# A change to a kernel

A Trainium2 kernel in Tile. Each change is traced through the code before it is run; then its result is given, and at the end why.

## The inputs

From the reference program:

~~~python
kernel_name = 'mk_prb_d1_jaxref_r4_2cd30c'
def setup_inputs(seed: int=0):
    np.random.seed(seed)
    _w = jnp.asarray
    def _L0_attn_setup():
        import jax, jax.numpy as jnp
        import numpy as np
        NUM_HEADS = 16
        HIDDEN = 256
        HEAD_DIM = HIDDEN // NUM_HEADS
        B, L = (1, 512)
        key = jax.random.key(seed)
        ks = jax.random.split(key, 5)
        scale = 1.0 / np.sqrt(HIDDEN)
        x = jax.random.normal(ks[0], (B, L, HIDDEN), dtype=jnp.float32)
        Wq = jax.random.normal(ks[1], (HIDDEN, HIDDEN), dtype=jnp.float32) * scale
        Wk = jax.random.normal(ks[2], (HIDDEN, HIDDEN), dtype=jnp.float32) * scale
        Wv = jax.random.normal(ks[3], (HIDDEN, HIDDEN), dtype=jnp.float32) * scale
        Wo = jax.random.normal(ks[4], (HIDDEN, HIDDEN), dtype=jnp.float32) * scale
        return {'x': x, 'Wq': Wq, 'Wk': Wk, 'Wv': Wv, 'Wo': Wo}
    _L0_attn_in = _L0_attn_setup()
    def _L0_ffn_setup():
        import jax, jax.numpy as jnp
        import numpy as np
        B, S, H, I, E, TOP_K = (1, 512, 256, 512, 8, 2)
        key = jax.random.key(seed)
        ks = jax.random.split(key, 6)
        x = jax.random.normal(ks[0], (B, S, H), dtype=jnp.float32)
        Wr = jax.random.normal(ks[1], (H, E), dtype=jnp.float32) * (1.0 / np.sqrt(H))
        br = jnp.zeros((E,), dtype=jnp.float32)
        W1 = jax.random.normal(ks[2], (E, H, I), dtype=jnp.float32) * (1.0 / np.sqrt(H))
        W3 = jax.random.normal(ks[3], (E, H, I), dtype=jnp.float32) * (1.0 / np.sqrt(H))
        W2 = jax.random.normal(ks[4], (E, I, H), dtype=jnp.float32) * (1.0 / np.sqrt(I))
        return {'x': x, 'Wr': Wr, 'br': br, 'W1': W1, 'W3': W3, 'W2': W2}
    _L0_ffn_in = _L0_ffn_setup()
    _d = {'L0_attn_x': _L0_attn_in['x'], 'L0_attn_Wq': _L0_attn_in['Wq'], 'L0_attn_Wk': _L0_attn_in['Wk'], 'L0_attn_Wv': _L0_attn_in['Wv'], 'L0_attn_Wo': _L0_attn_in['Wo'], 'L0_ffn_Wr': _L0_ffn_in['Wr'], 'L0_ffn_br': _L0_ffn_in['br'], 'L0_ffn_W1': _L0_ffn_in['W1'], 'L0_ffn_W3': _L0_ffn_in['W3'], 'L0_ffn_W2': _L0_ffn_in['W2']}
    _x0 = _d['L0_attn_x']
    _d['L0_attn_x'] = jax.random.normal(jax.random.fold_in(jax.random.key(seed), 1), (8, 1024, 256), dtype=_x0.dtype)
    del _x0
    return _d
~~~

## The kernel

This version passes the check below. Parts that the changes do not touch are left out, as marked.

~~~python
from contextlib import ExitStack
import concourse.bass as bass
import concourse.tile as tile
from concourse import mybir
from concourse._compat import with_exitstack
from concourse.masks import make_identity
F32 = mybir.dt.float32
I32 = mybir.dt.int32
BF16 = mybir.dt.bfloat16
U16 = mybir.dt.uint16
AF = mybir.ActivationFunctionType
ALU = mybir.AluOpType
AX = mybir.AxisListType
P = 128
HEADS = 16
HD = 16
HALF = P // HD
# ... lines 18 to 21 left out
def tile_attention_moe(
    ctx: ExitStack,
    tc: tile.TileContext,
    x: bass.AP,
    wqT: bass.AP,
    wkT: bass.AP,
    wvT: bass.AP,
    woT: bass.AP,
    wr: bass.AP,
    br: bass.AP,
    w1: bass.AP,
    w3: bass.AP,
    w2: bass.AP,
    out: bass.AP,
):
    nc = tc.nc
    B, L, H = x.shape
    E, _, I = w1.shape
    KC = H // P
    IC = I // P
    TB = 512
    NCH = TB // P
    N = B * L
    NBLK = N // TB
    BLK_PER_SEQ = L // TB
    NT = N // P
    NS = 2 * NT
    assert NS == P
    NF = NS + E - 1
    FB = 4
    FT = FB * NCH
    N1 = (2 * FT * P - E * (P - 1) + P - 1) // P
    N2 = NF - N1
    NR = 3
    NM = NF - NR
    assert N2 <= P and N1 <= 32 and 2 * FT * N1 + 32 <= KC * TB
# ... lines 58 to 64 stand in the diff
    dram = ctx.enter_context(tc.tile_pool(name="dram", bufs=1, space=bass.MemoryType.DRAM))
    one = ctx.enter_context(tc.tile_pool(name="one", bufs=1))
    two = ctx.enter_context(tc.tile_pool(name="two", bufs=2))
    three = ctx.enter_context(tc.tile_pool(name="three", bufs=3))
    masked = ctx.enter_context(tc.tile_pool(name="masked", bufs=6))
    ps_mm = ctx.enter_context(tc.tile_pool(name="ps_mm", bufs=4, space=bass.MemoryType.PSUM))
    ps_y = ctx.enter_context(tc.tile_pool(name="ps_y", bufs=2, space=bass.MemoryType.PSUM))
    ps_t = ctx.enter_context(tc.tile_pool(name="ps_t", bufs=2, space=bass.MemoryType.PSUM))
    f_one = ctx.enter_context(tc.tile_pool(name="f_one", bufs=1))
    f_two = ctx.enter_context(tc.tile_pool(name="f_two", bufs=2))
# ... lines 75 to 77 left out
    e_one = early.enter_context(tc.tile_pool(name="e_one", bufs=1))
    e_two = early.enter_context(tc.tile_pool(name="e_two", bufs=2))
    acc_d = dram.tile([FT * P, H], F32, name="acc_d")
    xnT_d = dram.tile([NBLK, P, KC * TB], F32, name="xnT_d")
    tab_d = [
        dram.tile([n, 3], F32, name=f"tab{b}_d") for b, n in enumerate((2 * FT * P, 1 + NS * P))
    ]
    acc_f = acc_d.rearrange("(t c p) h -> t p c h", p=P, c=NCH)
    x_rows = x.flatten_outer_dims()
    out_rows = out.flatten_outer_dims()
    in_order = tc.keep_in_program_order
# ... lines 89 to 98 stand in the diff
    wq_sb = const.tile([P, KC, H], F32, name="wq_sb")
    wkv_sb = const.tile([P, KC, 2, H], F32, name="wkv_sb")
    wo_sb = const.tile([P, KC, H], F32, name="wo_sb")
    wr_sb = const.tile([P, KC, 32], F32, name="wr_sb")
    br_sb = const.tile([P, E], F32, name="br_sb")
    nc.vector.memset(wr_sb, 0.0)
    in_order(nc.sync.dma_start(out=wr_sb[:, :, 0:E], in_=wr.rearrange("(k p) e -> p k e", p=P)))
    in_order(nc.sync.dma_start(out=br_sb, in_=br.partition_broadcast(P)))
    in_order(nc.sync.dma_start(out=wq_sb, in_=wqT.rearrange("(k p) o -> p k o", p=P)))
    for a, w in enumerate((wkT, wvT)):
        in_order(
            nc.sync.dma_start(out=wkv_sb[:, :, a, :], in_=w.rearrange("(k p) o -> p k o", p=P))
        )
    w2_sb = const.tile([P, E * IC * H], F32, name="w2_sb")
    for t in range(FB, FB + 2):
        load_x(t, nc.sync)
    ident = const.tile([P, P], F32, name="ident")
    make_identity(nc, ident)
    causal = const.tile([P, P], F32, name="causal")
    nc.gpsimd.memset(causal, 1.0)
    nc.gpsimd.affine_select(
        out=causal, in_=causal, pattern=[[1, P]], compare_op=ALU.is_ge,
        fill=0.0, base=0, channel_multiplier=-1,
    )
    before = const.tile([P, P], F32, name="before")
    nc.gpsimd.memset(before, 1.0)
    nc.gpsimd.affine_select(
        out=before, in_=before, pattern=[[1, P]], compare_op=ALU.is_ge,
        fill=0.0, base=-1, channel_multiplier=-1,
    )
    ones = const.tile([P, P], F32, name="ones")
    nc.gpsimd.memset(ones, 1.0)
    own = const.tile([P, HALF], F32, name="own")
    nc.gpsimd.memset(own, 1.0)
    nc.gpsimd.affine_select(
        out=own, in_=own, pattern=[[-HD, HALF]], compare_op=ALU.is_ge,
        fill=0.0, base=0, channel_multiplier=1,
    )
    nc.gpsimd.affine_select(
        out=own, in_=own, pattern=[[HD, HALF]], compare_op=ALU.is_ge,
# ... lines 139 to 147 left out
    cols = iota("cols", P, 1, 0, 0)
# ... lines 149 to 151 left out
    tab = f_one.tile([P, NS, 3], F32, name="tab")
    number1 = const.tile([P, 2 * FT], F32, name="number1")
    nc.gpsimd.iota(
        number1, pattern=[[1, 2 * FT]], base=1, channel_multiplier=2 * FT,
        allow_small_or_imprecise_dtypes=True,
    )
    from_end = iota("from_end", NT, 1, -NT, 0)
    count = f_one.tile([P, E, 1], F32, name="count")
# ... lines 160 to 163 left out
    from_last = const.tile([P, FT], F32, name="from_last")
    nc.gpsimd.iota(
        from_last, pattern=[[-1, FT]], base=-1 - FT, channel_multiplier=-2 * FT,
        allow_small_or_imprecise_dtypes=True,
    )
    warm = const.tile([P, 1], F32, name="warm")
# ... lines 170 to 174 left out
    def small_constants():
        nc.vector.tensor_reduce(
            fold, ident.rearrange("p (g r) -> p r g", r=32), op=ALU.add, axis=AX.X
        )
        yield
        nc.vector.tensor_reduce(
            par, own.rearrange("p (r a) -> p a r", a=2), op=ALU.add, axis=AX.X
        )
        yield
        nc.vector.tensor_copy(
            heads.rearrange("p (h d) -> p h d", d=HD),
            own.unsqueeze(2).to_broadcast([P, HALF, HD]),
# ... lines 187 to 200 stand in the diff
    turned = {}
    turned_first = []
    kept = {}
    def first_moments(t):
        less, rstd = (tab[:, t * NCH : (t + 1) * NCH, w] for w in (1, 2))
        st = f_two.tile([P, NCH, 6], F32, tag="st", name="st")
        mv = f_two.tile([P, NCH, 2], F32, tag="mv", name="mv")
        for c in range(NCH + 1):
            if c < NCH:
# ... lines 210 to 216 stand in the diff
        nc.gpsimd.tensor_tensor(rstd, v, neg_half, ALU.pow)
        yield
        nc.vector.scalar_tensor_tensor(less, mv[:, :, 0], -1.0, rstd, ALU.mult, ALU.mult)
        yield
    def moments(t, n):
        def small(name, *shape, dtype=F32):
            return f_two.tile([P, n * NCH, *shape], dtype, tag=name, name=name)
        less, rstd = (tab[:, t * NCH : (t + n) * NCH, w] for w in (1, 2))
        st = small("st", 6)
        mv = small("mv", 2)
        for c in range(n * NCH):
            nc.vector.bn_stats(st[:, c, :], xbs[t + c // NCH][:, c % NCH, :])
            nc.vector.bn_aggr(mv[:, c, :], st[:, c, :])
        v = small("v")
        nc.vector.tensor_scalar(v, mv[:, :, 1], EPS_NORM, None, ALU.add)
        half = small("half")
        nc.vector.tensor_scalar(half, v, -0.5, None, ALU.mult)
        bits = small("bits", dtype=I32)
        nc.vector.tensor_scalar(bits, v.bitcast(I32), 1, None, ALU.arith_shift_right)
        nc.vector.tensor_scalar(bits, bits, -1.0, float(0x5F3759DF), ALU.mult, ALU.add)
        y = bits.bitcast(F32)
        for i in range(4):
            sq = small("sq")
            nc.vector.tensor_tensor(sq, y, y, ALU.mult)
            nc.vector.tensor_tensor(sq, sq, half, ALU.mult)
            y_new = small(f"y{i % 2}") if i < 3 else rstd
            nc.vector.scalar_tensor_tensor(y_new, sq, 1.5, y, ALU.add, ALU.mult)
            y = y_new
        yield
        nc.vector.scalar_tensor_tensor(less, mv[:, :, 0], -1.0, rstd, ALU.mult, ALU.mult)
        yield
    def normalise(t):
        xb = xbs.pop(t)
        less, rstd = (tab[:, t * NCH : (t + 1) * NCH, w] for w in (1, 2))
        for c in range(NCH):
            if t < FB and (c % 2 == 0 or t == FB - 1):
                nc.vector.tensor_scalar(
                    xb[:, c, :], xb[:, c, :], rstd[:, c : c + 1], less[:, c : c + 1],
                    ALU.mult, ALU.add,
                )
            else:
                nc.scalar.activation(
                    xb[:, c, :], xb[:, c, :], AF.Identity, bias=less[:, c : c + 1],
                    scale=rstd[:, c : c + 1],
                )
        scaled[t] = xb
    def turn(t):
# ... lines 264 to 268 left out
        for k in range(KC):
            tp = ps_t.tile([P, TB], F32, tag="t", name="tp")
            for c in range(NCH):
                done = nc.tensor.transpose(
                    tp[:, bass.ts(c, P)], xn[:, c, bass.ts(k, P)], ident
                )
                if t == FB + 1:
                    in_order(done)
            nc.scalar.copy(xnT[:, k, :], tp)
# ... lines 278 to 280 left out
        elif t <= FB:
# ... lines 282 to 284 left out
    def logits(t):
        xnT = turned[t]
        lg_ps = ps_y.tile([P, P], F32, tag="y", name="lg_ps")
        for k in range(KC):
            for c in range(NCH):
                nc.tensor.matmul(
                    lg_ps[32 * c : 32 * c + 32, :], lhsT=wr_sb[:, k, :],
                    rhs=xnT[:, k, bass.ts(c, P)], start=(k == 0), stop=(k == KC - 1),
                    skip_group_check=True,
                )
        return lg_ps
    def add_logits(t, n, tp):
        a = t % ROUND
        if a == 0:
            lgs[t] = f_two.tile([P, ROUND * NCH, E], F32, tag="lg_all", name="lg_all")
        nc.vector.tensor_tensor(
            lgs[t - a][:, a * NCH : (a + n) * NCH, :],
            tp.rearrange("p (c e) -> p c e", e=32)[:, :, 0:E],
            br_sb.unsqueeze(1).to_broadcast([P, n * NCH, E]), ALU.add,
        )
    def logits_turned(t):
        lgT = f_two.tile([P, P], F32, tag="lgT", name="lgT")
        nc.scalar.copy(lgT, logits(t))
        tp = ps_y.tile([P, P], F32, tag="y", name="lg_t")
        nc.tensor.transpose(tp, lgT, ident)
# ... lines 310 to 317 stand in the diff
        n = (b - a) * NCH
        tiles = slice(a * NCH, b * NCH)
        def work(name, *shape):
            return f_three.tile([P, *shape], F32, tag=f"w{len(shape)}", name=name)
        desc_b = desc.unsqueeze(1).to_broadcast([P, n, E])
        lg = lgs.pop(a)
        hits = f_one.tile([P, 2, n, E], F32, tag="hits", name="hits")
        best = []
        for j in range(2):
            best.append(f_two.tile([P, n], F32, tag=f"best{j}", name="best"))
            nc.vector.tensor_reduce(best[j], lg, op=ALU.max, axis=AX.X)
            same = work("same", n, E)
            nc.vector.tensor_tensor(
                same, lg, best[j].unsqueeze(2).to_broadcast([P, n, E]), ALU.is_equal
            )
            nc.vector.tensor_tensor(same, same, desc_b, ALU.mult)
            first = work("first", n)
            nc.vector.tensor_reduce(first, same, op=ALU.max, axis=AX.X)
            nc.vector.tensor_tensor(
                hits[:, j], desc_b, first.unsqueeze(2).to_broadcast([P, n, E]), ALU.is_equal
            )
            if j == 0:
                rest = work("rest", n, E)
                nc.vector.scalar_tensor_tensor(
                    rest.rearrange("p t e -> p (t e)"),
                    hits[:, 0].rearrange("p t e -> p (t e)"), -3.0e38,
                    lg.rearrange("p t e -> p (t e)"), ALU.mult, ALU.add,
                )
                lg = rest
        diff = f_two.tile([P, n], F32, tag="diff", name="diff")
        nc.vector.tensor_tensor(diff, best[1], best[0], ALU.subtract)
        nc.scalar.activation(diff, diff, AF.Exp)
        both = f_one.tile([P, E, n], F32, tag="both", name="both")
# ... lines 351 to 356 stand in the diff
            nc.vector.tensor_copy(reset, new[:, :, 0:n])
        run = f_one.tile([P, E, n], F32, tag="run", name="run")
        nc.vector.tensor_tensor_scan(
            run.rearrange("p e t -> p (e t)"), reset.rearrange("p e t -> p (e t)"),
            both.rearrange("p e t -> p (e t)"), 0.0, ALU.mult, ALU.add,
        )
        cnt_ps = ps_y.tile([P, E * n + E], F32, tag="y", name="cnt_ps")
        for m, what in ((upto_neg, both), (ones, run)):
            counted = nc.tensor.matmul(
                cnt_ps[:, 0 : E * n], lhsT=m, rhs=what.rearrange("p e t -> p (e t)"),
                start=(m is upto_neg), stop=(m is ones),
            )
            if a > 0:
                in_order(counted)
# ... lines 371 to 376 stand in the diff
            pos, cnt_ps[:, 0 : E * n].rearrange("p (e t) -> p e t", e=E),
            count.to_broadcast([P, E, n]), ALU.add,
        )
        nc.vector.tensor_tensor(count[:, :, 0], cnt_ps[:, E * n :], count[:, :, 0], ALU.add)
        mine = f_one.tile([P, 2, n, E], F32, tag="mine4", name="mine")
        nc.vector.tensor_tensor(
            mine, pos.rearrange("p e t -> p t e").unsqueeze(1).to_broadcast([P, 2, n, E]), hits,
            ALU.mult,
# ... lines 385 to 398 stand in the diff
            without, both, -1.0, from_end[:, tiles].unsqueeze(1).to_broadcast([P, E, n]),
            ALU.add, ALU.mult,
        )
        if a == 0:
            nc.vector.tensor_reduce(free, without, op=ALU.max, axis=AX.X)
        else:
            most = work("most", E)
            nc.vector.tensor_reduce(most, without, op=ALU.max, axis=AX.X)
            nc.vector.tensor_tensor(free, free, most, ALU.max)
        for t in range(a, b):
            del turned[t]
        yield
    def other_tokens(short):
        at_0 = f_one.tile([P, E], F32, name="at_0")
        nc.vector.tensor_scalar(at_0, free, ident[:, 0:1], None, ALU.mult)
        at_0_ps = ps_y.tile([P, E], F32, tag="y", name="at_0_ps")
        in_order(nc.tensor.matmul(at_0_ps, lhsT=ones, rhs=at_0, start=True, stop=True))
        none = f_one.tile([P, E], F32, name="none")
        nc.vector.tensor_scalar(none, free, 0.5, None, ALU.is_lt)
        fill = f_one.tile([P, E], F32, name="fill")
        nc.vector.tensor_tensor(fill, at_0_ps, none, ALU.mult)
        nc.vector.tensor_tensor(fill, fill, free, ALU.add)
        nc.vector.tensor_scalar(fill, fill, -float(P), float(N), ALU.mult, ALU.add)
        nc.vector.tensor_scalar(none, none, row[:, 0:1], None, ALU.mult)
        nc.vector.tensor_tensor(fill, fill, none, ALU.subtract)
        nc.vector.tensor_tensor(fill, fill, short, ALU.mult)
        nc.vector.tensor_scalar(fill, fill, row[:, 0:1], None, ALU.add)
        return fill
    def sizes(up):
        rows_i = f_two.tile([P, E], I32, tag="rows_i", name="rows_i")
        nc.vector.tensor_scalar(rows_i, count[:, :, 0], float(P - 1 if up else 0), None, ALU.add)
        nc.vector.tensor_scalar(rows_i, rows_i, 7, None, ALU.arith_shift_right)
        rows = f_two.tile([P, E], F32, tag="rows", name="rows")
        nc.vector.tensor_tensor(rows, rows_i, base_row, ALU.subtract)
        return rows
    def add_up(rows, name):
        upto = f_one.tile([P, E], F32, name=name)
        nc.vector.tensor_tensor_scan(
            upto, ones[:, 0:1].to_broadcast([P, E]), rows, 0.0, ALU.mult, ALU.add
# ... lines 438 to 465 left out
    def places(n):
        place = f_one.tile([P, 2, n], I32, tag="place", name="place")
        nc.vector.tensor_copy(place, slot[:, :, 0:n])
        in_row = f_one.tile([P, 2, n], I32, tag="in_row", name="in_row")
        nc.vector.tensor_scalar(in_row, place, 7, None, ALU.arith_shift_right)
        nc.vector.tensor_scalar(place, place, P - 1, None, ALU.bitwise_and)
        return in_row, place
    def at_places(place, j, a, at):
        nc.vector.tensor_tensor(
            at, cols.unsqueeze(1).to_broadcast([P, PART, P]),
            place[:, j, a : a + PART].unsqueeze(2).to_broadcast([P, PART, P]), ALU.is_equal,
        )
        return at
    def one_hot(in_row, place, rows, j, a, n):
        at = at_places(
            place, j, a, f_two.tile([P, PART, P], BF16, tag="at_place", name="at_place")
        )
        held = f_two.tile([P, PART, n], BF16, tag="held", name="held")
        nc.vector.tensor_tensor(
            held, rows.unsqueeze(1).to_broadcast([P, PART, n]),
            in_row[:, j, a : a + PART].unsqueeze(2).to_broadcast([P, PART, n]), ALU.is_equal,
        )
        parts = f_two.tile([P, PART, 2, n], BF16, tag="parts", name="parts")
        nc.vector.tensor_scalar(parts[:, :, 0, :], held, row128[:, 0:1], None, ALU.mult)
        for i in range(PART):
            nc.scalar.mul(parts[:, i, 1, :], held[:, i, :], float(1 + j * NT + a + i))
        return at, parts
    def tokens(held, n, tiles, name):
        v = const.tile([P, n], I32, name=f"num{name}")
        nc.vector.tensor_scalar(v, held, -1.0, 0.0, ALU.add, ALU.max)
        src_i = const.tile([P, n], I32, name=f"src{name}")
        nc.vector.tensor_scalar(
            src_i, v, tiles - 1, 7, ALU.bitwise_and, ALU.logical_shift_left
        )
        at = f_one.tile([P, n], I32, tag="at_i", name="at_i")
        nc.vector.tensor_scalar(at, v, tiles.bit_length(), None, ALU.arith_shift_right)
        last_token[0] = nc.vector.tensor_tensor(src_i, src_i, at, ALU.add)
        return v, src_i
    last_token = [None]
    firsts = []
    rows_left = const.tile([1, 1], I32, name="rows_left")
# ... lines 507 to 526 stand in the diff
        _, te_i = numbers_of(past, N1, "1")
        taken = f_one.tile([P, E], F32, name="taken")
        nc.vector.tensor_copy(taken[:, 0:1], upto[:, 0:1])
        nc.vector.tensor_tensor(taken[:, 1:E], upto[:, 1:E], upto[:, 0 : E - 1], ALU.subtract)
        room = f_one.tile([P, E - 1], F32, name="room1")
        nc.vector.tensor_scalar(
            room, taken[:, 0 : E - 1], -1.0, float(ROWS), ALU.mult, ALU.add
        )
# ... lines 535 to 575 stand in the diff
                    skip_group_check=True,
                )
        yield
        sums4 = f_two.tile([P, P], F32, tag="lgT", name="sums4")
        nc.scalar.copy(sums4, sum_ps)
        ps = ps_y.tile([P, N1], F32, tag="y", name="first_ps")
        nc.tensor.matmul(ps, lhsT=sums4, rhs=fold[:, 0:N1], start=True, stop=True)
        num_i, src_i = tokens(ps, N1, FT, "1_i")
        batches[0] = tab_d[0], te_i, num_i, src_i, acc_d, src_i
        firsts.append(taken)
        yield
    def second_batch(taken):
        rows = sizes(True)
        left = f_one.tile([P, E], F32, name="left")
# ... lines 590 to 594 left out
        room = f_one.tile([P, E - 1], F32, name="room2")
        nc.vector.tensor_scalar(
            room, rows[:, 0 : E - 1], -1.0, float(ROWS), ALU.mult, ALU.add
        )
        nc.vector.tensor_tensor(room, room, taken[:, 1:E], ALU.add)
        of_tiles = rows_of(past, past, room, taken[:, 0:1], N2, "rows2")
        in_row, place = places(NT)
        short = f_one.tile([P, E], F32, name="short")
        nc.vector.tensor_scalar(short, rows, 1.5, None, ALU.is_lt)
        num_i = const.tile([P, N2], I32, name="of2_i")
        all_held = f_one.tile([P, N2], F32, name="all_held")
        yield
        for j in range(2):
            for a in range(0, NT, 16):
                ps = ps_y.tile([P, 2, N2], F32, tag="y", name="held_ps")
                for b in range(a, a + 16, PART):
                    at, parts = one_hot(in_row, place, of_tiles, j, b, N2)
                    for i in range(PART):
                        nc.tensor.matmul(
                            ps.rearrange("p w n -> p (w n)"), lhsT=at[:, i, :],
                            rhs=parts[:, i].rearrange("p w n -> p (w n)"),
                            start=(b + i == a), stop=(b + i == a + 15),
                        )
                for w in range(2):
                    if j == 0 and a == 0 and w == 0:
                        nc.vector.tensor_copy(all_held, ps[:, 0, :])
                    else:
                        nc.vector.tensor_tensor(all_held, ps[:, w, :], all_held, ALU.add)
                if j == 0 and a == 16:
                    fill = other_tokens(short)
                    fills = f_one.tile([P, N2], F32, name="fills")
                    for e in range(E):
                        mine = fills
                        if e > 0:
                            mine = f_two.tile([P, N2], F32, tag="mine", name="mine")
                        nc.vector.tensor_scalar(
                            mine, te, float(e), fill[:, e : e + 1], ALU.is_equal, ALU.mult
                        )
                        if e > 0:
                            nc.vector.tensor_tensor(fills, fills, mine, ALU.add)
                yield
        nc.vector.tensor_copy(num_i, all_held)
        _, src_i = tokens(all_held, N2, NT, "2_i")
        empty = f_one.tile([P, N2], F32, tag="at_i", name="empty")
        nc.vector.tensor_scalar(empty, all_held, 0.5, None, ALU.is_lt)
        nc.vector.tensor_tensor(empty, empty, fills, ALU.mult)
        dst_i = const.tile([P, N2], I32, name="dst2_i")
# ... lines 642 to 649 stand in the diff
        nc.vector.scalar_tensor_tensor(dst, z, 0.0, neg, ALU.max, ALU.add)
        yield
    def own_v(va, c, a, b):
        pairs = va[:, c, a:b].rearrange("p g s d -> p g (s d)")
        return pairs.rearrange("p g (q d) -> p g q d", d=HD)[:, :, 0:4:3, :]
    sums = [None]
    blocks = {}
    xnTs = {}
    def fetch(t):
        xnTs[t] = two.tile([P, KC, TB], F32, tag="xnT", name="xnT")
        in_order(
            nc.sync.dma_start(out=xnTs[t].rearrange("p k l -> p (k l)"), in_=xnT_d[t])
        )
    def begin(t):
        names = dict(
            qT=[KC, TB], qm=[KC, 2, TB], kn=[NCH, H], kT=[KC, TB], rden=[NCH, KC, P]
        )
        tiles = {n: one.tile([P, *d], F32, tag=n, name=n) for n, d in names.items()}
        blocks[t] = tiles["qT"], tiles["qm"], tiles["kT"], tiles["kn"], va, tiles["rden"]
    def project_q(t, o):
        qT = blocks[t][0]
        z = ps_mm.tile([P, TB], F32, tag="mm", name="zq")
        for k in range(KC):
            nc.tensor.matmul(
                z, lhsT=wq_sb[:, k, bass.ts(o, P)], rhs=xnTs[t][:, k, :],
                start=(k == 0), stop=(k == KC - 1),
            )
        yield
        yield from elu1(qT[:, o, :], z)
    def mask_q(t, o):
        qT, qm = blocks[t][0:2]
# ... lines 681 to 687 stand in the diff
                    z[:, i, :], lhsT=xnTs[t][:, k, bass.ts(c + i, P)], rhs=wkv_sb[:, k, a, :],
                    start=(k == 0), stop=(k == KC - 1),
                )
        return z
    def project_k(t, c):
# ... lines 693 to 699 stand in the diff
        yield
        for i in range(2):
            nc.scalar.copy(
                own_v(va, c + i, 0, HALF),
                z[:, i, :].rearrange("p (g s d) -> p g s d", d=HD, s=2),
            )
        yield
    def project(t):
        if t > 0:
            begin(t)
            for o in range(KC):
                for _ in project_q(t, o):
                    pass
                mask_q(t, o)
                yield
            for c in range(0, NCH, 2):
                for _ in project_k(t, c):
                    pass
                yield
        else:
            for _ in range(4):
                yield
        qT, qm, kT, kn, va, rden = blocks[t]
        upto_t = two.tile([P, KC], F32, tag="upto_t", name="upto_t")
        fresh = t % BLK_PER_SEQ == 0
        qks = []
        for o in range(KC):
            tp = ps_t.tile([P, TB], F32, tag="t", name="tp")
            for c in range(NCH):
                nc.tensor.transpose(
                    tp[:, bass.ts(c, P)], kn[:, c, bass.ts(o, P)], ident
                )
            nc.scalar.copy(kT[:, o, :], tp)
            ksum = two.tile([P, TB], F32, tag="ksum", name="ksum")
            nc.vector.tensor_tensor_scan(
                ksum, ones[:, 0:1].to_broadcast([P, TB]), kT[:, o, :],
                0.0 if fresh else sums[0][:, o : o + 1], ALU.mult, ALU.add,
            )
            nc.vector.tensor_copy(upto_t[:, o : o + 1], ksum[:, TB - 1 : TB])
            nc.vector.tensor_tensor(ksum, qT[:, o, :], ksum, ALU.mult)
# ... lines 740 to 771 left out
    def scores(t, c):
        qT, qm, kT, kn, va, rden = blocks[t]
        span = bass.ts(c, P)
        s_ps = [ps_mm.tile([P, KC, 2, P], F32, tag="mm", name="s_ps") for r in range(4)]
# ... lines 776 to 782 left out
        s_sb = []
        for r in range(4):
            sm = masked.tile([P, KC * 2, P], F32, tag="s_sb", name="s_sb")
# ... lines 786 to 801 left out
    def weigh(both_ps, t, c, s_sb):
        qT, qm, kT, kn, va, rden = blocks[t]
# ... lines 804 to 828 left out
        if not last:
            new = three.tile([P, KC, P], F32, tag="kv", name="kv")
# ... lines 831 to 843 left out
    def attend(t, c, oT):
        if c == 0:
            ats[t] = one.tile([P, NCH, H], F32, tag="at", name=f"at{t}")
# ... lines 847 to 852 left out
        at = ats[t]
        nc.scalar.copy(at[:, c, :], a_ps)
        to = acc_f if t < FB and not copied else of
        if t == NBLK - 1 and c >= NCH - 2:
            some = slice(0 if c == NCH - 2 else c, c + 1)
# ... lines 858 to 863 left out
    def block_steps(t):
        for i, _ in enumerate(project(t)):
# ... lines 866 to 872 left out
        yield
        done = None
        for c in range(NCH):
# ... lines 876 to 882 left out
            yield
        behind.append(done)
        if t + 1 == NBLK:
            attend(*behind.pop())
            yield
# ... lines 888 to 891 left out
    def attention():
        for t in range(NBLK):
            yield from block_steps(t)
    steps = attention()
    copied = []
    def attend_upto(n, apart=True):
        first = True
        while steps_made[0] < min(n, LAST):
            if apart and not first and steps_made[0] % STEPS not in TOGETHER:
                break
            next(steps)
            steps_made[0] += 1
            first = False
    EN = mybir.EngineType
    with tc.manual_schedule(engines={EN.DVE, EN.Activation, EN.PE, EN.Pool}):
        constants = small_constants()
        next(constants)
        for _ in range(WARMING):
            idle_ps = ps_mm.tile([P, TB], F32, tag="mm", name="idle_ps")
            nc.tensor.matmul(idle_ps[:, 0:P], lhsT=ident, rhs=causal, start=True, stop=True)
        lgT4 = e_one.tile([P, FB, P], F32, name="lgT4")
        lg_ps = {}
# ... lines 914 to 925 stand in the diff
                begin(0)
                next(qs[0])
            elif t == 0:
# ... lines 929 to 992 stand in the diff
        some = slice(a * E // 4, (a + 1) * E // 4)
        in_order(
            nc.sync.dma_start(
                out=w2_sb.rearrange("p (c h) -> p c h", h=H)[
                    :, a * E * IC // 4 : (a + 1) * E * IC // 4, :
                ],
                in_=w2[some].rearrange("e (c p) h -> p (e c) h", p=P),
            )
        )
    for t in range(1, FB + 1):
        in_order(
            nc.sync.dma_start(out=xnT_d[t], in_=kept.pop(t).rearrange("p k l -> p (k l)"))
        )
    def copy_rows(a, b):
        for t in range(a, b):
            rows = slice(t * TB, (t + 1) * TB)
            in_order(nc.sync.dma_start(out=acc_d[rows, :], in_=x_rows[rows, :]))
    copy_rows(0, FB // 2)
    table = nc.sync.dma_start(
        out=tab_d[0].rearrange("(p j i) w -> p j (i w)", j=2, i=FT),
        in_=tab.rearrange("p (j i) w -> p j (i w)", j=2)[:, :, 0 : FT * 3],
    )
    in_order(table)
# ... lines 1016 to 1026 left out
    def of_tile(j):
        return (*batches[0], j) if j < N1 else (*batches[1], j - N1)
    def ffn_load(j):
        table, _, num_i, src_i, _, _, i = of_tile(j)
        xg[j] = ffn4.tile([P, H], F32, tag="xg", name="xg")
# ... lines 1032 to 1076 left out
    def expert_of(j, engine):
        _, te_i, _, _, _, _, i = of_tile(j)
# ... lines 1079 to 1096 left out
    def ffn_hidden(j, last=False):
        gu = []
        for s in range(2):
# ... lines 1100 to 1102 left out
            ps = ps_mm.tile([P, IC, P], F32, tag="mm", name="gu_ps")
            for i in range(IC):
                for k in range(KC):
                    done = nc.tensor.matmul(
                        ps[:, i, :], lhsT=w13[:, k, bass.ts(i, P)], rhs=xgT[j][:, k, :],
                        start=(k == 0), stop=(k == KC - 1),
                    )
                    if last:
                        in_order(done)
            gu.append(ps)
        hT = ffn2.tile([P, IC, P], F32, tag="hT", name="hT")
        silu = nc.scalar.activation(hT, gu[0], AF.Silu)
        if j == 0:
            in_order(silu)
        nc.vector.tensor_tensor(hT, gu[1], hT, ALU.mult)
        hs[j] = hT
    def ffn_out(j, last=False):
        hT = hs.pop(j)
        e = expert_of(j, mybir.EngineType.PE)
        y_ps = ps_y.tile([P, H], F32, tag="y", name="y_ps")
        for i in range(IC):
            done = nc.tensor.matmul(
                y_ps, lhsT=hT[:, i, :], rhs=w2_sb[:, bass.ds(e * (IC * H) + i * H, H)],
                start=(i == 0), stop=(i == IC - 1),
            )
            if last:
                in_order(done)
        ys[j] = ffn5.tile([P, H], F32, tag="y", name="y")
        nc.vector.tensor_scalar(ys[j], y_ps, entry.pop(j)[:, 0:1], None, ALU.mult)
    def ffn_store(j):
        _, _, _, _, rows, dst_i, i = of_tile(j)
        nc.gpsimd.indirect_dma_start(
            out=rows[:, :],
            out_offset=bass.IndirectOffsetOnAxis(ap=dst_i[:, i : i + 1], axis=0),
            in_=ys.pop(j), in_offset=None, compute_op=ALU.add,
        )
    stored = [0]
    def ffn_step(j, behind):
        while loaded[0] < min(NM, j + (5 if j >= READ else 4)):
            ffn_load(loaded[0])
# ... lines 1143 to 1148 stand in the diff
            ffn_turn(j + 1)
        elif j + 1 < NM:
            ffn_join(j + 1)
        if j > 0 and j != NM - 1:
            ffn_out(j - 1)
        for _ in range(2):
            if stored[0] < j - behind:
                ffn_store(stored[0])
                stored[0] += 1
    TURNED = 27
    gathered = ffn_load(0)
    with tc.issue_after(gathered.ins):
        in_order(nc.gpsimd.tensor_copy(te_late, batches[0][1]))
    for j in range(1, 3):
        ffn_load(j)
    loaded = [3]
    ffn_weights(0)
    copy_rows(FB // 2, FB)
# ... lines 1167 to 1178 stand in the diff
    AHEAD = 2 + LISTS // 2 + 3 * (READ - LISTS) // 2
    for j in range(NM + 1):
        if j + 1 < TURNED:
            ffn_norm(j + 1)
        if TURNED <= j + 2 < NM:
            ffn_norm(j + 2)
            ffn_halves(j + 2)
        t = FB + j
        counting = FB < t <= NBLK and t % ROUND == 0
        if counting and t == NBLK:
            for _ in routing:
                pass
        if 0 < j and t < NBLK:
            if j % 2 == 0:
                with tc.issue_after((last_token if j < 4 else last_masked)[0].ins):
                    for _ in moments(t, 2):
# ... lines 1195 to 1197 left out
            if t + 5 < NBLK:
                load_x(t + 5, nc.scalar)
            add_logits(t, 1, logits_turned(t))
            if (t + 1) % ROUND == 0:
                routing = route(t + 1 - ROUND, t + 1)
                next(routing)
        if j == LISTS:
            in_order(
                nc.sync.dma_start(
                    out=tab_d[1][1 : 1 + NS * P, :].rearrange("(p i) w -> p (i w)", p=P),
                    in_=tab.rearrange("p i w -> p (i w)"),
                )
            )
            in_order(nc.sync.dma_start(out=tab_d[1][0:1, :], in_=before[0:1, 0:3]))
            lists = second_batch(taken)
        if LISTS <= j < READ:
            next(lists)
        if LISTS <= j < LISTS + NBLK - FB:
            t = FB + j - LISTS
            rows = slice(t * TB, (t + 1) * TB)
            in_order(nc.sync.dma_start(out=out_rows[rows, :], in_=x_rows[rows, :]))
# ... lines 1219 to 1279 left out
~~~

## The check

Each version is built for the chip and then run in the instruction-level simulator with its race detector on. The run must end, and the outputs must be finite and agree with the reference within bounds. A version can fail by a data race, a semaphore race, a deadlock, NaN or inf, wrong values, a read of memory that it has not written, or a refusal by the build. The simulator fills memory that was never written with NaN and refuses most reads of bytes that still belong to an earlier tile. Tile gives a tile its slot at its first write; tiles of one tag take their slots in the order in which the code first writes them, while other ready work may be reordered; a deadlock over slots is found when the kernel is built. The race detector takes semaphore waits and drains, with what follows from them, as order. Queue order serves between TensorE's matmuls and transposes, except in the row-tile case below; on another engine it does not order a compute instruction's write after an earlier compute instruction's read, whatever the distance. It also counts as data races, when nothing orders them, two engines on one PSUM bank and 32-partition quadrant, reads included; two matmuls from different row tiles of one tiling mode into one bank and quadrant; and two Pool instructions in which different Q7 cores both read or both write the same 16 partitions, the cores being counted from each operand's start partition. A wait on an engine's compute instruction covers its earlier compute instructions. Most reads of SBUF or PSUM bytes last written under another tensor's name are refused, padding included.

## Change 1, to the kernel above

~~~diff
--- before.py
+++ after.py
@@ -58,7 +58,9 @@
     ROWS = N // P
     ROUND = 4
     PART = 4
-    WARMING = 14
+    BY_ACT = 8
+    BY_POOL = 14
+    WARMING = 18
     xf = x.flatten_outer_dims().rearrange("(t c p) h -> t p c h", p=P, c=NCH)
     of = out.flatten_outer_dims().rearrange("(t c p) h -> t p c h", p=P, c=NCH)
     const = ctx.enter_context(tc.tile_pool(name="const", bufs=1))
@@ -89,10 +91,7 @@
     xbs = {}
     for t in range(FB):
         xbs[t] = e_one.tile([P, NCH, H], F32, name=f"xb{t}")
-        step = NCH // 2 if t == 0 else NCH
-        for c in range(0, NCH, step):
-            some = slice(c, c + step)
-            in_order(nc.sync.dma_start(out=xbs[t][:, some, :], in_=xf[t][:, some, :]))
+        in_order(nc.sync.dma_start(out=xbs[t], in_=xf[t]))
     def load_x(t, queue):
         xbs[t] = f_x.tile([P, NCH, H], F32, tag="xb", name=f"xb{t}")
         in_order(queue.dma_start(out=xbs[t], in_=xf[t]))
@@ -187,14 +186,9 @@
         )
         yield
     va = const.tile([P, NCH, HALF, 2, PAIR], F32, name="va")
-    nc.gpsimd.memset(va, 0.0)
     own_of = const.tile([P, KC, PAIR], F32, name="own_of")
-    nc.gpsimd.memset(own_of, 0.0)
     upto_neg = const.tile([P, P], F32, name="upto_neg")
-    nc.gpsimd.tensor_scalar(upto_neg, before, -1.0, None, ALU.add)
     base_row = iota("base_row", E, ROWS, 0, 0)
-    for o in range(KC):
-        nc.gpsimd.tensor_copy(own_of[:, o, o * HALF : (o + 1) * HALF], own)
     causal_b = causal.unsqueeze(1).to_broadcast([P, 4, P])
     lgs = {}
     scaled = {}
@@ -210,7 +204,7 @@
                 nc.vector.bn_stats(st[:, c, :], xbs[t][:, c, :])
             if c > 0:
                 nc.vector.bn_aggr(mv[:, c - 1, :], st[:, c - 1, :])
-            if t == FB and c == 1:
+            if c == NCH - 2:
                 yield
         v = f_two.tile([P, NCH], F32, tag="v", name="v")
         nc.vector.tensor_scalar(v, mv[:, :, 1], EPS_NORM, None, ALU.add)
@@ -310,8 +304,14 @@
         return tp
     MOST = FT
     new = f_one.tile([P, E, MOST], F32, name="new")
-    nc.gpsimd.memset(new, 1.0)
-    nc.gpsimd.memset(new[:, :, 0:1], 0.0)
+    def later_constants():
+        nc.gpsimd.memset(new, 1.0)
+        nc.gpsimd.memset(new[:, :, 0:1], 0.0)
+        nc.gpsimd.tensor_scalar(upto_neg, before, -1.0, None, ALU.add)
+        nc.gpsimd.memset(own_of, 0.0)
+        for o in range(KC):
+            nc.gpsimd.tensor_copy(own_of[:, o, o * HALF : (o + 1) * HALF], own)
+        nc.gpsimd.memset(va, 0.0)
     slot = f_one.tile([P, 2, NT], F32, name="slot")
     free = f_one.tile([P, E], F32, name="free")
     def route(a, b):
@@ -351,6 +351,15 @@
         by_tile = both.rearrange("p e t -> p t e")
         nc.vector.tensor_tensor(by_tile, hits[:, 0], hits[:, 1], ALU.add)
         yield
+        def weights_of():
+            den2 = work("den2", n)
+            nc.vector.tensor_scalar(den2, diff, 1.0, None, ALU.add)
+            wt = tab[:, tiles, 0]
+            nc.vector.reciprocal(wt, den2)
+            second = slice(NT + a * NCH, NT + b * NCH)
+            nc.vector.tensor_tensor(tab[:, second, 0], diff, wt, ALU.mult)
+            if a > 0:
+                nc.vector.tensor_copy(tab[:, second, 1:3], tab[:, tiles, 1:3])
         reset = new[:, :, 0:n]
         if n < MOST:
             reset = f_one.tile([P, E, n], F32, tag="reset", name="reset")
@@ -371,6 +380,8 @@
         nc.tensor.matmul(
             cnt_ps[:, E * n :], lhsT=ones, rhs=run[:, :, n - 1], start=True, stop=True
         )
+        if a == 0:
+            weights_of()
         yield
         pos = f_one.tile([P, E, n], F32, tag="pos", name="pos")
         nc.vector.tensor_tensor(
@@ -385,14 +396,8 @@
         )
         nc.vector.tensor_reduce(slot[:, :, tiles], mine, op=ALU.add, axis=AX.X)
         yield
-        den2 = work("den2", n)
-        nc.vector.tensor_scalar(den2, diff, 1.0, None, ALU.add)
-        wt = tab[:, tiles, 0]
-        nc.vector.reciprocal(wt, den2)
-        second = slice(NT + a * NCH, NT + b * NCH)
-        nc.vector.tensor_tensor(tab[:, second, 0], diff, wt, ALU.mult)
         if a > 0:
-            nc.vector.tensor_copy(tab[:, second, 1:3], tab[:, tiles, 1:3])
+            weights_of()
         yield
         without = f_one.tile([P, E, n], F32, tag="pos", name="without")
         nc.vector.scalar_tensor_tensor(
@@ -507,20 +512,26 @@
     batches = [None, None]
     def first_batch():
         in_row, place = places(FT)
-        late = FT - 2 * PART
         marks = blocks[0][5].rearrange("p c k l -> p (c k l)")
         marked = marks[:, 0 : 2 * FT * N1].rearrange("p (c n) -> p c n", n=N1)
         nc.gpsimd.memset(marks[:, 2 * FT * N1 : 2 * FT * N1 + 32], 0.0)
-        less_place = f_one.tile([P, late], F32, name="less_place")
-        nc.scalar.mul(less_place, place[:, 1, 0:late], -1.0)
-        place_f = f_one.tile([P, 2 * PART], F32, name="place_f")
-        nc.gpsimd.tensor_copy(place_f, place[:, 1, late:FT])
-        late_at = [masked.tile([P, PART, P], F32, tag="s_sb", name="late_at") for _ in range(2)]
-        for i in range(2 * PART):
-            nc.gpsimd.tensor_scalar(
-                late_at[i // PART][:, i % PART, :], cols, place_f[:, i : i + 1],
-                number1[:, FT + late + i : FT + late + i + 1], ALU.is_equal, ALU.mult,
-            )
+        less_place = f_one.tile([P, BY_ACT], F32, name="less_place")
+        nc.scalar.mul(less_place, place[:, 1, 0:BY_ACT], -1.0)
+        place_p = f_one.tile([P, FT], F32, name="place_p")
+        nc.gpsimd.tensor_copy(place_p[:, BY_ACT:FT], place[:, 1, BY_ACT:FT])
+        place_v = f_one.tile([P, FT + FT - BY_POOL], F32, name="place_v")
+        nc.vector.tensor_copy(place_v[:, 0:FT], place[:, 0, 0:FT])
+        nc.vector.tensor_copy(place_v[:, FT:], place[:, 1, BY_POOL:FT])
+        made = [
+            masked.tile([P, PART, P], F32, tag="s_sb", name="made_at")
+            for _ in range(FT // PART)
+        ]
+        def at_one(engine, at, c, place_c):
+            engine.tensor_scalar(
+                at, cols, place_c, number1[:, c : c + 1], ALU.is_equal, ALU.mult
+            )
+        for i in range(BY_ACT, BY_POOL):
+            at_one(nc.gpsimd, made[i // PART][:, i % PART, :], FT + i, place_p[:, i : i + 1])
         upto = add_up(sizes(False), "upto1")
         nc.vector.tensor_scalar(upto, upto, float(N1), None, ALU.min)
         past = past_experts(upto, N1, e_one, "past")
@@ -535,41 +546,38 @@
         jumps = e_one.tile([P, N1, E - 1], F32, name="jumps")
         rows = rows_of(past, jumps, room, None, N1, "rows1")
         yield
-        mid_at = [masked.tile([P, PART, P], F32, tag="s_sb", name="mid_at") for _ in range(2)]
-        for i in range(late):
+        for i in range(BY_ACT):
+            at = made[i // PART][:, i % PART, :]
+            nc.scalar.activation(at, cols, AF.Square, bias=less_place[:, i : i + 1])
             nc.scalar.activation(
-                mid_at[i // PART][:, i % PART, :], cols, AF.Square,
-                bias=less_place[:, i : i + 1],
-            )
-            nc.scalar.activation(
-                mid_at[i // PART][:, i % PART, :], mid_at[i // PART][:, i % PART, :], AF.Relu,
-                bias=number1[:, FT + i : FT + i + 1], scale=from_last[:, i : i + 1],
-            )
+                at, at, AF.Relu, bias=number1[:, FT + i : FT + i + 1],
+                scale=from_last[:, i : i + 1],
+            )
+        yield
         nc.vector.tensor_tensor(
             marked, rows.unsqueeze(1).to_broadcast([P, 2 * FT, N1]),
             in_row.rearrange("p j t -> p (j t)").unsqueeze(2).to_broadcast([P, 2 * FT, N1]),
             ALU.is_equal,
         )
-        nc.vector.tensor_tensor(
-            marked[:, 0:FT], marked[:, 0:FT],
-            number1[:, 0:FT].unsqueeze(2).to_broadcast([P, FT, N1]), ALU.mult,
-        )
-        yield
         sum_ps = ps_y.tile([P, P], F32, tag="y", name="sum_ps")
-        groups = [(late_at, 2), (None, 0), (mid_at, 0), (mid_at, 1), (None, 1), (late_at, 3)]
-        groups += [(None, 2), (None, 3)]
-        for n, (made, g) in enumerate(groups):
-            if made is None:
-                at = at_places(
-                    place, 0, g * PART,
-                    e_two.tile([P, PART, P], F32, tag="at_first", name="at_first"),
-                )
+        groups = [(1, 2), (1, 0), (0, 0), (0, 1), (1, 1), (0, 2), (0, 3), (1, 3)]
+        for n, (j, g) in enumerate(groups):
+            if j == 0:
+                at = e_two.tile([P, PART, P], F32, tag="at_first", name="at_first")
+                for i in range(PART):
+                    c = g * PART + i
+                    at_one(nc.vector, at[:, i, :], c, place_v[:, c : c + 1])
             else:
-                at = made[g % 2]
-            if n == 1:
-                yield
+                at = made[g]
+                for i in range(PART):
+                    c = g * PART + i
+                    if c >= BY_POOL:
+                        at_one(
+                            nc.vector, at[:, i, :], FT + c,
+                            place_v[:, FT + c - BY_POOL : FT + c - BY_POOL + 1],
+                        )
             for i in range(PART):
-                c = N1 * ((0 if made is None else FT) + g * PART + i)
+                c = N1 * (j * FT + g * PART + i)
                 nc.tensor.matmul(
                     sum_ps[32 * i : 32 * i + 32, :], lhsT=marks[:, c : c + 32],
                     rhs=at[:, i, :], start=(n == 0), stop=(n == len(groups) - 1),
@@ -642,8 +650,9 @@
         nc.vector.tensor_tensor(dst_i, src_i, empty, ALU.add)
         batches[1] = tab_d[1], te_i, num_i, src_i, out_rows, dst_i
         yield
-    def elu1(dst, z):
-        neg = two.tile([P, TB], F32, tag="neg", name="neg")
+    def elu1(dst, z, neg=None):
+        if neg is None:
+            neg = two.tile([P, TB], F32, tag="neg", name="neg")
         nc.scalar.activation(neg, z, AF.Relu, scale=-1.0)
         nc.scalar.activation(neg, neg, AF.Exp, scale=-1.0)
         yield
@@ -681,7 +690,10 @@
         for a in range(2):
             nc.scalar.mul(qm[:, o, a, :], qT[:, o, :], par[:, a : a + 1])
     def project_kv(t, c, a):
-        z = ps_mm.tile([P, 2, H], F32, tag="mm", name="zkv"[:2] + "kv"[a])
+        if t == 0 and a == 1:
+            z = ps_t.tile([P, 2, H], F32, tag="t", name="zv")
+        else:
+            z = ps_mm.tile([P, 2, H], F32, tag="mm", name="zkv"[:2] + "kv"[a])
         for i in range(2):
             for k in range(KC):
                 nc.tensor.matmul(
@@ -693,7 +705,8 @@
         kn = blocks[t][3]
         z = project_kv(t, c, 0)
         yield from elu1(
-            kn[:, c : c + 2, :].rearrange("p c h -> p (c h)"), z.rearrange("p c h -> p (c h)")
+            kn[:, c : c + 2, :].rearrange("p c h -> p (c h)"), z.rearrange("p c h -> p (c h)"),
+            blocks[t][2][:, c // 2, :] if t == 0 else None,
         )
     def project_v(t, c):
         z = project_kv(t, c, 1)
@@ -914,12 +927,16 @@
         parts = [first_moments(t) for t in range(FB + 1)]
         qs = [project_q(0, o) for o in range(KC)]
         next(parts[0])
+        next(parts[0])
         for t in range(FB):
             next(parts[t + 1])
             next(parts[t])
             normalise(t)
             if t == 2:
                 nc.scalar.copy(lgT4[:, 0, :], lg_ps.pop(0))
+            elif t == FB - 1:
+                nc.vector.tensor_copy(lgT4[:, 1, :], lg_ps.pop(1))
+            next(parts[t + 1])
             turn(t)
             if t == 1:
                 xnTs[0] = turned_first.pop()
@@ -929,64 +946,63 @@
                 lg_ps[0] = logits(0)
             else:
                 lg_ps[t - 1] = logits(t - 1)
+        later_constants()
+        nc.vector.tensor_copy(lgT4[:, 2, :], lg_ps.pop(2))
+        next(constants)
         next(parts[FB])
         lg4 = ps_t.tile([P, FB * P], F32, tag="t", name="lg4")
-        for t in range(1, FB - 1):
-            nc.vector.tensor_copy(lgT4[:, t, :], lg_ps.pop(t))
-        for t in range(FB - 1):
+        for t in range(2):
             nc.tensor.transpose(lg4[:, bass.ts(t, P)], lgT4[:, t, :], ident)
-        next(constants)
-        next(parts[FB])
         nc.scalar.copy(lgT4[:, FB - 1, :], logits(FB - 1))
-        nc.tensor.transpose(lg4[:, bass.ts(FB - 1, P)], lgT4[:, FB - 1, :], ident)
+        for t in range(2, FB):
+            nc.tensor.transpose(lg4[:, bass.ts(t, P)], lgT4[:, t, :], ident)
         nc.scalar.copy(tab[:, NT : NT + FT, 1:3], tab[:, 0:FT, 1:3])
         add_logits(0, FB, lg4)
         next(qs[1])
         normalise(FB)
         next(qs[0])
         turn(FB)
+        def keep_busy(n, *cols_of):
+            for _ in range(n):
+                idle_ps = ps_mm.tile([P, TB], F32, tag="mm", name="idle_ps")
+                nc.tensor.matmul(idle_ps[:, 0:P], lhsT=ident, rhs=causal, start=True, stop=True)
+        keep_busy(4)
         routing = route(0, FB)
         next(routing)
         next(qs[1])
         next(routing)
-        next(qs[0])
         next(routing)
         listing = first_batch()
+        ks = [project_k(0, c) for c in range(0, NCH, 2)]
+        next(ks[0])
         next(listing)
         next(listing)
+        next(ks[1])
         lg_t = logits(FB)
-        ks = [project_k(0, c) for c in range(0, NCH, 2)]
-        for k in ks:
-            next(k)
-        lgT = f_two.tile([P, P], F32, tag="lgT", name="lgT")
-        nc.scalar.copy(lgT, lg_t)
         vs = [project_v(0, c) for c in range(0, NCH, 2)]
         next(vs[0])
         next(listing)
-        next(routing)
+        next(listing)
+        for q in qs:
+            next(q)
+        next(constants)
+        next(vs[1])
+        lgT = f_two.tile([P, P], F32, tag="lgT", name="lgT")
+        nc.scalar.copy(lgT, lg_t)
+        nc.scalar.activation(warm, ones[:, 0:1], AF.Silu)
+        for k in ks:
+            next(k)
+        mask_q(0, 0)
         next(vs[0])
-        mask_q(0, 0)
-        next(listing)
-        next(qs[1])
-        next(constants)
-        next(listing)
-        nc.scalar.activation(warm, ones[:, 0:1], AF.Silu)
         mask_q(0, 1)
         next(vs[1])
         lg_t = ps_y.tile([P, P], F32, tag="y", name="lg_t")
         nc.tensor.transpose(lg_t, lgT, ident)
-        for k in ks:
-            next(k)
         add_logits(FB, 1, lg_t)
         for _ in moments(FB + 1, 1):
             pass
-        next(vs[1])
-        attend_upto(3, False)
-        for _ in range(3):
-            idle_ps = ps_mm.tile([P, TB], F32, tag="mm", name="idle_ps")
-            nc.tensor.matmul(
-                idle_ps, lhsT=ident, rhs=blocks[0][0][:, 0, :], start=True, stop=True
-            )
+        attend_upto(2, False)
+        keep_busy(14)
         next(routing)
     taken = firsts.pop()
     for a in range(4):
@@ -1143,6 +1159,10 @@
             loaded[0] += 1
         if j + 2 < NM:
             ffn_weights(j + 2)
+        if j < 3:
+            load_x(FB + 3 + j, nc.sync)
+        if j == 0:
+            in_order(nc.sync.dma_start(out=wo_sb, in_=woT.rearrange("(k p) o -> p k o", p=P)))
         if j < NM:
             ffn_hidden(j, j == NM - 1)
         if j + 1 < TURNED:
@@ -1167,12 +1187,7 @@
     ffn_norm(0)
     ffn_turn(0)
     ffn_weights(1)
-    for t in range(FB + 2, FB + 6):
-        load_x(t, nc.sync)
-        if t == FB + 3:
-            in_order(
-                nc.sync.dma_start(out=wo_sb, in_=woT.rearrange("(k p) o -> p k o", p=P))
-            )
+    load_x(FB + 2, nc.sync)
     LATE = 3
     LISTS = NBLK - FB
     READ = LISTS + 10
~~~

### Trace

1. Hunks in order.
- Constants: `BY_ACT = 8`, `BY_POOL = 14`, `WARMING = 18`.
- `xb0` is loaded by one DMA.
- The Pool fills of `va`, `own_of`, `upto_neg` and `new` move into `later_constants()`.
- `first_moments` yields at `c == NCH - 2` for every t.
- `route` gains `weights_of()`, called earlier when `a == 0`.
- `first_batch`: new `place_p`, `place_v` and `made` (tag `s_sb`); number1 is folded into `at` for j = 0; the groups and yields change.
- `elu1` takes `neg`; block 0's k path passes slices of kT.
- `project_kv` at t = 0, a = 1 uses `ps_t`.
- The manual section is reordered, with `keep_busy` and `attend_upto(2, False)`.
- `load_x` and `wo_sb` loads move into `ffn_step`.

2. Sizes: H = 256, KC = 2, TB = 512, NCH = 4, N = 8192, NBLK = 16, NT = 64, FT = 16. N1 = (4096 - 1016 + 127) // 128 = 25.

3. `first_moments` now has three yields: after c = 2, after `rstd`, after `less`. Parts[0] gets two nexts before the loop and its third at t = 0. Parts[1] gets its first at the head of t = 0, its second after `normalise(0)`, and its third at t = 1 before `normalise(1)`. Parts[4] gets two at t = 3 and the third from the single `next(parts[FB])`, before `normalise(FB)`. At most two `mv` tiles are live against `bufs=2`. Every less/rstd is written before its reader.

4. Are the moved Pool constants read before they are written? `later_constants()` is traced before `route(0, FB)` (reads `new`, `upto_neg`) and before the `project_v` copies into `va`. `small_constants` reads only `ident` and `own` in its printed lines. Every write precedes its printed readers.

5. Logits tiles in ps_y (2 slots): lg0 at t = 0 is copied at t = 2 before `logits(1)`. lg1 is copied by Vector at t = 3 before `logits(2)`. lg2 is copied after the loop, before `logits(3)`. All four columns of lgT4 are written before their transposes, and lg4 is read only after all four. No third slot is needed.

6. `first_batch` indices. Pool makes i = 8..13: made[2] whole, then made[3] slots 0 and 1. Scalar makes i = 0..7: made[0] and made[1]. Vector makes c = 14 and 15 from place_v columns 16 and 17, and place_v is 18 wide. place_p is written in 8..15 and read in 8..13. For j = 0 the factor number1[c] moves from `marked` to `at`; the product is unchanged. Both pointer scalars of `at_one` are F32, so the Trainium skill's VectorE page, which wants one dtype for two scalars, is met. Four `s_sb` tiles fit 6 slots.

7. Groups: (1,2),(1,0),(0,0),(0,1),(1,1),(0,2),(0,3),(1,3) name each (j, g) once. `start` is at n = 0 for each i, and each i has its own 32-partition quadrant, so no start clears another's bits. The last lhsT slice is 775:807, inside the written 832.

8. Slots in `ps_mm`: zq0, zq1, zk0, zk1 are four live tiles against 4 buffers. The four idle tiles come while only zq0 and zq1 are held, and allocation is from a free pool, so two slots rotate. zv0 and zv1 use `ps_t`, after lg4 and turn(FB) are evacuated. The next `mm` tile, from `keep_busy(14)`, follows the q and k finals. `neg` has two tiles, held by the q's; the k's use kT[:, 0, :] and kT[:, 1, :], each [P, 512], overwritten only later by `kT[:, o, :]` copies. No cycle shows.

9. Generator counts for the others. project_q has 3 yields: qs[0] gets 3 (t = 1, after normalise(FB), the `for q` loop), and qs[1] gets 3. project_k and project_v have 2 each and get 2. first_batch has 4 yields (after rows, after the ACT loop, after the matmuls, at the end) and gets 2 + 2. constants gets 3, with `par` made at the second, ahead of mask_q.

10. Does `route(0, FB)` still run to its end? Its yields in the new text:
- (1) after `by_tile`.
- (2) after the counts and `weights_of()`.
- (3) after the `tensor_reduce` into `slot`.
- (4) after `if a > 0: weights_of()`.
- (5) after `without`, `free` and `del turned[t]`.

The old section had five `next(routing)`. The new one keeps the first, the one after `next(qs[1])`, the next one, and the last after `keep_busy(14)`; the one after `next(listing)` is deleted. That is four. The yield before `without` was not removed, so for a = 0 the fourth next runs from yield 3 to yield 4 and emits nothing. The block holding `nc.vector.tensor_reduce(free, without, op=ALU.max, axis=AX.X)` is not traced.

11. Can something later resume it? The printed drain is `if counting and t == NBLK`. `counting` needs `FB < t` and `t % ROUND == 0`, so its first true value is t = 8, at j = 4. At j = 3, t = 7, `routing = route(t + 1 - ROUND, t + 1)` replaces the generator. A bare next in unseen lines would have raised StopIteration had it followed the old five nexts twice over; only an unseen drain loop before j = 3 could help, and none is printed. Some lines of the j loop are left out.

12. Consequence. `free` is only allocated: `free = f_one.tile([P, E], F32, name="free")`. route(4, 8) has a = 4, so it takes the else branch: `nc.vector.tensor_tensor(free, free, most, ALU.max)`. Its first access to `free` is a read of bytes nobody wrote under that name. Later `other_tokens` would also use it for fill rows.

13. Remaining places. `load_x`: tile 6 before the loop, then 7, 8, 9 in ffn_step 0, 1, 2. `moments(6, 2)` at j = 2 needs 6 and 7, and `moments(8, 2)` at j = 4 needs 8 and 9; both are there if ffn_step(j) runs in iteration j, whose call is left out. The `wo_sb` load must precede `attend`, which is unseen. After `attend_upto(2, False)`, catching up rests on left-out lines.

14. Weighing: places, slots, PSUM groups and the other generators hold. The routing count is one short, and the lost stage is the only initial write of `free`. The read happens on every schedule, ahead of any value comparison. The forecast is a read of never-written memory; NaN is the second candidate if the read is let through. The remaining doubt is an unseen drain.

Verdict before the run: it reads memory that it has not written, or goes out of bounds (chance of passing: 9 in 100).

### Result

The version read memory that it had not written, or went out of bounds.

~~~text
RuntimeError: Attempt to read data for sbuf tensor free_174 (id: 43) accessed memory that's uninitialized
~~~

## Trying a fix

Steps 10 to 12 found it: `free_174` is the tile `free`, left unwritten because `route(0, FB)` is advanced four times across five yields. A fifth `next(routing)` at the section's end supplies its first write and keeps the stages that `route(4, 8)` shares unchanged.

~~~diff
--- before.py
+++ after.py
@@ -1005,4 +1005,5 @@
         keep_busy(14)
         next(routing)
+        next(routing)
     taken = firsts.pop()
     for a in range(4):
~~~

The fifth advance emits `without` and the `tensor_reduce` into `free` before `route(4, 8)` reads it, and runs the missing `del turned[t]`. `without` reuses the `pos` slot after `mine` has read it, as before the change, so no new space or order is needed. The other generator counts match their yields. The remaining risk is a second fault hidden behind this one, likely in the moved `wo_sb` and `load_x` loads, whose readers are partly unseen. Chance of passing: 81 in 100.

The patched version passed the check.

The pass confirms that the fifth advance gives `free` its write before the first read, and the second-fault risk that the forecast guessed at in partly unseen loads did not show; the patched version was not run on a chip. The patch cures the fault: it emits the missing block and adds no wait merely to quiet a check. It gives up no part of the change; for a = 0 the fourth `next(routing)` still emits nothing.

## Why change 1 failed

The rule is the check's own: memory must be written before it is read. A generator emits nothing past the yield at which its last `next` stopped it. Before the change, five nexts matched the five yields of `route(0, FB)`, so the plain write of `free` always came before the first maximum.

The fault would also reach a chip (not run): by the code, the maximum and `other_tokens` would take stale SBUF bytes and lack the first 16 tiles, so the filler rows' token numbers would be unreliable.

The trace in hindsight. The forecast was right. Step 10 decided it, and step 12 followed it to `free`. Step 11 is wrong in "twice over": the fifth of the old nexts stops at the last yield, so a single bare next after it already raises StopIteration. Its "only an unseen drain loop before j = 3 could help" is too narrow: a single next with a default value in the left-out lines would also have emitted the `without` block. The failing run settles that doubt: nothing in the left-out lines wrote `free` first. The patched version keeps the `attend_upto(2, False)` call and the moved `load_x` and `wo_sb` loads, so those doubts in step 13 close for the simulator.

To carry over. When a change to a hand-ordered schedule moves work between stages of a Python generator or deletes a `next`, count yields against nexts for every caller, and check that each stage whose result is read later, here the first write of an accumulator, is still emitted before its first reader.
